# A change to a kernel

A Trainium2 kernel in raw Bass. Each change is traced through the code before it is run; then its result is given, and at the end why.

## The inputs

From the reference program:

~~~python
kernel_name = 'mk_decoder_postln_d1_seqx_r8_7bde76'
~~~

The reference program's inputs, by name, type and shape:

~~~text
x: float32 [8, 128, 512]
ctx_1024: float32 [8, 128, 128]
mask_SxS2_ff0: float32 [128, 128]
L0_attn_in_proj_w: float32 [18560, 512]
L0_attn_conv_w: float32 [10240, 1, 4]
L0_attn_conv_b: float32 [10240]
L0_attn_dt_bias: float32 [128]
L0_attn_A_log: float32 [128]
L0_attn_D: float32 [128]
L0_attn_norm_w: float32 [8192]
L0_attn_out_proj_w: float32 [512, 8192]
L0_ffn_W_gate: float16 [1792, 512]
L0_ffn_W_up: float16 [1792, 512]
L0_ffn_W_down: float16 [512, 1792]
~~~

## The kernel

This version passes the check below. Parts that the changes do not touch are left out, as marked.

~~~python
from contextlib import ExitStack
import numpy as np
import concourse.bass as bass
from concourse import mybir
F32 = mybir.dt.float32
F32R = mybir.dt.float32r
F16 = mybir.dt.float16
BF16 = mybir.dt.bfloat16
ALU = mybir.AluOpType
ACT = mybir.ActivationFunctionType
AX = mybir.AxisListType
P = 128
BATCH = 8
SEQ = 128
HID = 512
TOK = BATCH * SEQ
KD = HID // P
HALF = 512
HB = HALF // SEQ
HEADS = 128
HD = 64
GROUPS = 8
TILES = HEADS * HD // P
TPG = TILES // GROUPS
TPH = 4
TAPS = 4
EPS = 1e-5
NEVER = -3.0e38
WARM = 14
GATE0, HS0, B0, C0, DT0 = 0, TILES, 2 * TILES, 2 * TILES + GROUPS, 2 * TILES + 2 * GROUPS
PER = TPG + 1
STEPS = GROUPS * PER
def holds_bc(s):
    return s % PER == 0
def tile_at(s):
    return s - s // PER - 1
def conv_at(s):
    return 2 * s + 2 * ((s + PER - 1) // PER)
KV = 8
REP = 4
AD = 16
FF = 1792
MT = FF // P
CHUNKS = BATCH * KD
VW = 32
X2_STEPS = (27, 29, 31, 33)
FAR = 3.0e38
def build(nc, x_nat, x_t, w_in, conv_w, conv_b, dt_bias, a_log, d_skip, norm_w, w_out, ctx_nat, ctx_t, attn_mask,
          w_gate, w_up, w_down, out):
    cum_dram = nc.dram_tensor("cum_scratch", [HEADS + 2, 2, HALF], F32).ap()
    ctx = ExitStack()
    with ctx:
        def sem(name):
            return ctx.enter_context(nc.semaphore(name))
        def sb(name, shape, dt, stack=ctx):
            return stack.enter_context(nc.sbuf_tensor(name, shape, dt))
        def bank(name):
            return ctx.enter_context(nc.psum_tensor(name, [P, HALF], F32))
# ... lines 59 to 62 left out
        ps_y = [bank("ps_y0"), bank("ps_y1")]
        acc = sb("acc", [P, BATCH, HID], F32)
        ident = sb("ident", [P, P], F32)
        ones = sb("ones", [P, P], F32)
        s2 = ExitStack()
        def sb2(name, shape, dt):
            return sb(name, shape, dt, s2)
# ... lines 70 to 72 left out
        g_hi = sb2("g_hi", [P, TPH, TOK], F32R)
        g_lo = sb2("g_lo", [P, TPH, TOK], F32R)
# ... lines 75 to 87 left out
        neg_cum = sb2("neg_cum", [P, BATCH, HEADS], F32)
        cb = sb2("cb", [P, BATCH, SEQ], F32)
        sq_acc = sb2("sq_acc", [P, TOK], F32)
        sq_tmp = sb2("sq_tmp", [P, 2, HALF], F32)
        dt_tok = sb2("dt_tok", [P, BATCH, HEADS], F32)
        cw = sb2("cw", [P, TILES + 2 * GROUPS, TAPS], F32)
        cbias = sb2("cbias", [P, TILES + 2 * GROUPS], F32)
        d_col = sb2("d_col", [P, TILES], F32)
        nw = sb2("nw", [P, TILES], F32)
        dtb_col = sb2("dtb_col", [P, 1], F32)
        a_col = sb2("a_col", [P, 1], F32)
        rstd_g = sb2("rstd_g", [P, BATCH], F32)
        s2.close()
        s3 = ExitStack()
        def sb3(name, shape, dt):
            return sb(name, shape, dt, s3)
        k_rep = sb3("k_rep", [P, BATCH, KD, SEQ], F32)
        v_raw = sb3("v_raw", [P, BATCH, P], F32)
        v_ext = sb3("v_ext", [P, BATCH, KV, VW], F32)
        mask_sb = sb3("mask_sb", [P, SEQ], F32)
        kbd_mask = sb3("kbd_mask", [P, 2, REP], F32)
        k_bd0 = sb3("k_bd0", [P, REP, SEQ], F32)
        sb3("fill_x", [P, 376], F32)
        h_hi = sb3("h_hi", [P, MT, HALF], F32R)
        wd_sb = sb3("wd_sb", [P, MT, HID], F32R)
# ... lines 113 to 128 left out
        sb3("fill_w", [P, 752], F32)
        pr = [sb3(f"pr{i}", [P, 2 * REP, SEQ], F32) for i in range(2)] + [pr2]
        pr_t = [sb3(f"pr_t{i}", [P, 2, HALF], F32) for i in range(2)] + [pr_t2]
        wg_sb = sb3("wg_sb", [P, MT, HID], F16)
        wu_sb = sb3("wu_sb", [P, MT, HID], F16)
        x2_hi = sb3("x2_hi", [P, KD, TOK], F16)
        x2_lo = sb3("x2_lo", [P, KD, TOK], F16)
        s3.close()
        s4 = ExitStack()
        h_lo = sb("h_lo", [P, MT, HALF], F32R, s4)
        s4.close()
        S = {n: sem(n) for n in (
            "passed", "id_zero", "ident_ok", "ones_ok", "par_in", "x_in", "xt_in0", "xt_in1",
            "xt_in2", "xt_in3", "x_hi_ok", "x_lo_ok",
            "wdt_in", "wdt_hi", "wdt_lo", "ps_dt", "dt_act", "dt_dve", "a_exp", "dt_tr", "dt_tok_ok", "cum_out",
            "cum_tr", "neg_cum_ok",
            "cb_ps", "cb_sb",
            "w_in0", "w_in1", "w_hi_ok", "w_lo_ok", "hs_ps", "gate_ps", "c_ok", "tap",
            "silu_ok", "sg_ok", "tr_ok", "xdt_ok", "bc_in0", "bc_in1", "bc_ok", "causal", "exp_ok", "m_ok",
            "y_ps", "t_ok", "g_ok", "g_hi_ok", "g_lo_ok", "sq_ok", "sq_add", "wo_in0", "wo_in1", "wo_sc_ok", "wo_hi_ok", "wo_lo_ok",
            "o_ps", "gacc_ok", "ss_ps", "ss_part", "rstd_v", "rstd_root", "rstd_inv", "acc_ok",
            "k_in", "v_in", "m3_in", "m3_neg", "v_zero", "v_ones", "v_ok", "kbd_m", "kbd_ok",
            "st1", "mv1", "var1", "root1", "inv1", "x1_ok", "q_ps", "q_sb",
            "s_ps", "s_max", "p_exp", "pt_ps", "pt_a", "pt_v", "pv_ps", "pvs_ok", "back_ps", "rec_ok", "att_ok",
            "xa_ok", "st2", "mv2", "var2", "root2", "inv2", "x2_ok", "x2_tr", "x2_hi_ok", "x2_lo_ok",
            "wg_in", "wu_in", "wd_in0", "wd_in1", "wd_ok", "gate4_ps", "up4_ps", "sil_ok", "h_ok", "h_hi_ok", "h_lo_ok",
            "dn_ps", "r_ok", "st3", "mv3", "var3", "root3", "inv3", "y_ok", "y_st0", "y_st1",
        )}
        W_IN = [S["w_in0"], S["w_in1"]]
        BC_IN = [S["bc_in0"], S["bc_in1"]]
        WO_IN = [S["wo_in0"], S["wo_in1"]]
        WD_IN = [S["wd_in0"], S["wd_in1"]]
        Y_ST = [S["y_st0"], S["y_st1"]]
        XT_IN = [S[f"xt_in{k}"] for k in range(KD)]
        def need(eng, semaphore, value):
            if value > 0:
                eng.wait_ge(semaphore, value)
        def wait_alone(eng, semaphore, value):
            eng.wait_ge(semaphore, value)
            eng.sem_inc(S["passed"], 1)
        def half(ap, h):
            return ap[:, h * HB:(h + 1) * HB, :]
        def flat(ap):
            return ap.rearrange("p b s -> p (b s)")
        x_raw = g_acc[:, :, :].rearrange("p (k h) s -> p k (h s)", k=KD)
        dt_v, dt_u, dt_w, dt_l = (x_raw[:, k, :] for k in range(KD))
        def mm3(eng, ps, whi, wlo, xhi, xlo, k, n):
            eng.matmul(ps, whi, xhi, start=(k == 0), stop=False)
            eng.matmul(ps, whi, xlo, start=False, stop=False)
            return eng.matmul(ps, wlo, xhi, start=False, stop=(k == n - 1))
        def project(eng, ps, slot, sub, h, ks=range(KD)):
            t0, t1 = h * HALF, (h + 1) * HALF
            for k in ks:
                ins = mm3(eng, ps[:, :], w_hi[slot][:, sub, k, :], w_lo[slot][:, sub, k, :],
                          x_hi[:, k, t0:t1], x_lo[:, k, t0:t1], k, KD)
            return ins
        def tap_ap(ps, h, j):
            src = ps[:, :].rearrange("p (b s) -> p b s", s=SEQ)[:, :, 0:SEQ - j]
            return src, conv[h][:, :, j:SEQ]
        S_PS = (ps_hs, ps_dec)
        LAST_PS = ps_hs + ps_gate + ps_dec + ps_gate
        PV_PS = ps_y[0]
        BACK_PS = ps_y[1]
# ... lines 192 to 194 left out
            def w_tile(dst, e):
                return sp.dma_start(dst, w_in[e])
            def w_load(s):
                if holds_bc(s):
                    tiles = (B0 + s // PER, C0 + s // PER)
                else:
                    tiles = (HS0 + tile_at(s), GATE0 + tile_at(s))
                for sub in range(2):
                    w_tile(w_raw[s % 2][:, sub], tiles[sub]).then_inc(W_IN[s % 2], 16)
            def cum_load(t, bh):
                src = cum_dram[2 * t:2 * t + 2, bh, :].unsqueeze(0).broadcast_to([P, 2, HALF])
                sp.dma_start(cum_bc[bh][:, :, :], src).then_inc(BC_IN[bh], 16)
# ... lines 207 to 267 left out
        def _(pool):
            gp = nc.gpsimd
            gp.memset(ident[:, :], 0.0).then_inc(S["id_zero"], 1)
            gp.memset(ones[:, :], 1.0).then_inc(S["ones_ok"], 1)
            pool.wait_ge(S["id_zero"], 1)
            gp.affine_select(out=ident[:, :], in_=ident[:, :], compare_op=ALU.not_equal, fill=1.0, base=0,
                             pattern=[[-1, P]], channel_multiplier=1).then_inc(S["ident_ok"], 1)
            def w_lo_part(slot, subs):
                return gp.tensor_tensor(w_lo[slot][:, subs], w_raw[slot][:, subs],
                                        w_hi[slot][:, subs].bitcast(F32), ALU.subtract)
            def split(s):
                slot = s % 2
                wait_alone(pool, W_IN[slot], 32 * (s // 2) + 32)
                if s >= 2:
                    pool.wait_ge(S["gate_ps"], 2 * s - 2)
                gp.tensor_copy(w_hi[slot][:, :], w_raw[slot][:, :]).then_inc(S["w_hi_ok"], 1)
                pool.wait_ge(S["w_hi_ok"], s + 1)
                w_lo_part(slot, slice(0, 2)).then_inc(S["w_lo_ok"], 1)
            def keep_causal(t, bh):
                wait_alone(pool, BC_IN[bh], 16 * t + 16)
                part = cum_bc[bh][:, :, :].rearrange("p e (b s) -> p (e b) s", s=SEQ)
                gp.affine_select(out=part, in_=part, compare_op=ALU.is_ge, fill=NEVER, base=0,
                                 pattern=[[0, 2 * HB], [1, SEQ]], channel_multiplier=-1).then_inc(S["causal"], 1)
            def differences(t, bh):
                if t == 0:
                    pool.wait_ge(S["neg_cum_ok"], bh + 1)
                pool.wait_ge(S["causal"], 2 * t + bh + 1)
                part = cum_bc[bh][:, :, :].rearrange("p e (b s) -> p e b s", s=SEQ)
                start = half(neg_cum, bh)[:, :, 2 * t:2 * t + 2].rearrange("p b e -> p e b").unsqueeze(3)
                gp.tensor_tensor(part, part, start.broadcast_to([P, 2, HB, SEQ]), ALU.add).then_inc(S["bc_ok"], 1)
            def add_square(t, bh):
                wait_alone(pool, S["sq_ok"], 2 * t + bh + 1)
                part = sq_acc[:, bh * HALF:(bh + 1) * HALF]
                if t % TPG == 0:
                    if t:
                        wait_alone(pool, S["ss_ps"], t // TPG)
                    gp.tensor_copy(part, sq_tmp[:, bh, :]).then_inc(S["sq_add"], 1)
                else:
                    pool.wait_ge(S["sq_add"], 2 * t + bh - 1)
                    gp.tensor_tensor(part, part, sq_tmp[:, bh, :], ALU.add).then_inc(S["sq_add"], 1)
            pool.wait_ge(S["wdt_hi"], 1)
            w_lo_part(1, slice(0, 1)).then_inc(S["wdt_lo"], 1)
            pool.wait_ge(S["w_lo_ok"], 1)
            pool.wait_ge(S["ps_dt"], 2)
            split(1)
            split(2)
            for bh in range(2):
                keep_causal(0, bh)
                differences(0, bh)
            split(3)
            for s in range(STEPS):
                if 2 <= s < STEPS - 2:
                    split(s + 2)
                if holds_bc(s):
                    if s:
                        add_square(tile_at(s - 1), 0)
                        add_square(tile_at(s - 1), 1)
                    continue
                t = tile_at(s)
                j = t % TPH
                if t % TPG:
                    add_square(t - 1, 0)
                    add_square(t - 1, 1)
                if t + 1 < TILES:
                    for bh in range(2):
                        keep_causal(t + 1, bh)
                        differences(t + 1, bh)
                if j == 0 and t:
                    wait_alone(pool, S["o_ps"], BATCH * (t // TPH))
                wait_alone(pool, S["wo_sc_ok"], t + 1)
                gp.tensor_copy(wo_hi[:, j, :], wo_sc[:, t % 2, :]).then_inc(S["wo_hi_ok"], 1)
                pool.wait_ge(S["wo_hi_ok"], t + 1)
                gp.tensor_tensor(wo_lo[:, j, :], wo_sc[:, t % 2, :], wo_hi[:, j, :].bitcast(F32),
                                 ALU.subtract).then_inc(S["wo_lo_ok"], 1)
            pool.wait_ge(S["gate_ps"], 2 * STEPS)
            gp.memset(v_ext[:, :, :, :], 0.0).then_inc(S["v_zero"], 1)
            gp.affine_select(out=kbd_mask[:, :, :], in_=ones[:, 0:2 * REP].rearrange("p (a b) -> p a b", a=2),
                             compare_op=ALU.is_ge, fill=0.0, base=0, pattern=[[-64, 2], [-AD, REP]],
                             channel_multiplier=1).then_inc(S["kbd_m"], 1)
            pool.wait_ge(S["kbd_m"], 1)
            gp.affine_select(out=kbd_mask[:, :, :], in_=kbd_mask[:, :, :],
                             compare_op=ALU.is_ge, fill=0.0, base=AD - 1, pattern=[[64, 2], [AD, REP]],
                             channel_multiplier=-1).then_inc(S["kbd_m"], 1)
            pool.wait_ge(S["kbd_m"], 2)
            gp.tensor_tensor(kbd_mask[:, 0, :], kbd_mask[:, 0, :], kbd_mask[:, 1, :], ALU.add).then_inc(S["kbd_m"], 1)
            pool.wait_ge(S["v_zero"], 1)
            gp.memset(v_ext[:, :, :, AD:AD + 1], 1.0).then_inc(S["v_ones"], 1)
            pool.wait_ge(S["v_ones"], 1)
            wait_alone(pool, S["v_in"], 16)
            gp.tensor_copy(v_ext[:, :, :, 0:AD], v_raw[:, :, :].rearrange("p b (g d) -> p b g d", d=AD))\
                .then_inc(S["v_ok"], 1)
            pool.wait_ge(S["kbd_m"], 3)
            pool.wait_ge(S["k_in"], 16 * 2 * REP)
            for i in range(CHUNKS):
                need(pool, S["s_ps"], 2 * i - 2)
                gp.tensor_tensor(k_bd[i % 2][:, :, :],
                                 k_rep[:, i // KD, i % KD, :].unsqueeze(1).broadcast_to([P, REP, SEQ]),
                                 kbd_mask[:, 0, :].unsqueeze(2).broadcast_to([P, REP, SEQ]),
                                 ALU.mult).then_inc(S["kbd_ok"], 1)
            pool.wait_ge(S["acc_ok"], BATCH * GROUPS)
            pool.wait_ge(S["o_ps"], 2 * BATCH * GROUPS)
            for m in range(MT):
                wait_alone(pool, WD_IN[m % 2], 16 * (m // 2) + 16)
                gp.tensor_copy(wd_sb[:, m, :], wd_raw[:, m % 2, :]).then_inc(S["wd_ok"], 1)
        @block.scalar
        def _(act):
# ... lines 374 to 393 left out
            def conv_channels(s, sub):
                if holds_bc(s):
                    return TILES + (0, GROUPS)[sub] + s // PER
                return tile_at(s)
            def first_tap(s, sub, h):
                c = conv_at(s) + 2 * sub + h
                need(act, S["silu_ok"], c - 1)
                if sub:
                    act.wait_ge(S["gate_ps"], 2 * s + h + 1)
                else:
                    act.wait_ge(S["hs_ps"], 2 * s + h + 1)
                at = conv_channels(s, sub)
                sc.activation(flat(conv[h][:, :, :]), (ps_hs, ps_gate)[sub][h][:, :], ACT.Identity,
                              bias=cbias[:, at:at + 1], scale=cw[:, at, TAPS - 1:TAPS]).then_inc(S["c_ok"], 1)
            def slot_free(s, h):
                if s < 2:
                    return
                if holds_bc(s - 2):
                    act.wait_ge(S["cb_ps"], 2 * ((s - 2) // PER) + 2)
                else:
                    act.wait_ge(S["g_ok"], 2 * tile_at(s - 2) + h + 1)
            def silu(s, sub, h):
                c = conv_at(s) + 2 * sub + h
                slot_free(s, h)
                act.wait_ge(S["tap"], 3 * c + 3)
                sc.activation(half((hs, sg)[sub][s % 2], h), conv[h][:, :, :], ACT.Silu).then_inc(S["silu_ok"], 1)
            def gate(s, h):
                slot_free(s, h)
                act.wait_ge(S["gate_ps"], 2 * s + h + 1)
                sc.activation(flat(half(sg[s % 2], h)), ps_gate[h][:, :], ACT.Silu).then_inc(S["sg_ok"], 1)
            def decay(t, q):
                bh, e = q // 2, q % 2
                if e == 0:
                    act.wait_ge(S["bc_ok"], 2 * t + bh + 1)
                if t % TPG == 0 and bh == 0:
                    act.wait_ge(S["cb_sb"], 2 * (t // TPG) + e + 1)
                need(act, S["m_ok"], 4 * t + q - 1)
                sc.activation(ps_dec[e][:, :], cum_bc[bh][:, e, :], ACT.Exp).then_inc(S["exp_ok"], 1)
            def squares(t, bh):
                act.wait_ge(S["g_ok"], 2 * t + bh + 1)
                sc.activation(g_hi[:, t % TPH, bh * HALF:(bh + 1) * HALF], ps_y[bh][:, :], ACT.Copy)\
                    .then_inc(S["g_hi_ok"], 1)
                need(act, S["sq_add"], 2 * t + bh - 1)
                sc.activation(sq_tmp[:, bh, :], ps_y[bh][:, :], ACT.Square).then_inc(S["sq_ok"], 1)
            def root_group(g):
                act.wait_ge(S["rstd_v"], g + 1)
                sc.activation(rstd_g[:, :], rstd_g[:, :], ACT.Sqrt).then_inc(S["rstd_root"], 1)
# ... lines 441 to 449 left out
            def scale_out(t):
                act.wait_ge(WO_IN[t % 2], 16 * (t // 2) + 16)
                need(act, S["wo_lo_ok"], t - 1)
                sc.activation(wo_sc[:, t % 2, :], wo_raw[:, t % 2, :], ACT.Copy, scale=nw[:, t:t + 1])\
                    .then_inc(S["wo_sc_ok"], 1)
            for s in range(STEPS):
                more = s + 1 < STEPS
                if s == 0:
# ... lines 458 to 466 left out
                    for h in range(2):
                        act.wait_ge(S["cum_tr"], h + 1)
                        sc.activation(half(neg_cum, h), ps_y[h][:, :].rearrange("p (b h) -> p b h", b=HB), ACT.Copy,
                                      scale=-1.0).then_inc(S["neg_cum_ok"], 1)
                    silu(1, 0, 1)
                    gate(1, 1)
                    continue
                if holds_bc(s):
                    squares(tile_at(s - 1), 0)
                    first_tap(s + 1, 0, 0)
                    squares(tile_at(s - 1), 1)
                    first_tap(s + 1, 0, 1)
                    for h in range(2):
                        silu(s + 1, 0, h)
                        gate(s + 1, h)
                    continue
                t = tile_at(s)
                inner = t % TPG > 0
                if t and not inner:
                    root_group(t // TPG - 1)
                decay(t, 0)
                decay(t, 1)
                if inner:
                    squares(t - 1, 0)
                decay(t, 2)
                if more:
                    first_tap(s + 1, 0, 0)
                if inner:
                    squares(t - 1, 1)
                decay(t, 3)
                if not more:
# ... lines 498 to 517 left out
            act.wait_ge(S["gate_ps"], 2 * STEPS)
            def root(stage, n, cols):
                act.wait_ge(S[f"var{stage}"], n + 1)
                part = rstd[stage - 1][:, cols]
                sc.activation(part, part, ACT.Sqrt).then_inc(S[f"root{stage}"], 1)
            def keep_queries(b):
                act.wait_ge(S["q_ps"], b + 1)
                need(act, S["s_ps"], 2 * KD * (b - 1))
                sc.activation(q_t[b % 2][:, :, :].rearrange("p k s -> p (k s)"), BACK_PS[:, :], ACT.Copy,
                              scale=-AD ** -0.5).then_inc(S["q_sb"], 1)
            def exponentials(i, par):
                act.wait_ge(S["s_max"], 2 * i + par + 1)
                for r in range(REP):
                    n = par * REP + r
                    e = sc.activation(pr[i % 3][:, n, :], pr[i % 3][:, n, :], ACT.Exp, scale=-1.0,
                                      bias=neg_max[:, i % 3, n:n + 1])
                e.then_inc(S["p_exp"], 1)
            def keep_turned(i):
                act.wait_ge(S["pt_ps"], 2 * i + 1)
                need(act, S["pv_ps"], 2 * (i - 3) + 2)
                sc.activation(pr_t[i % 3][:, 0, :], ps_gate[0][:, :], ACT.Copy).then_inc(S["pt_a"], 1)
            def keep_values(n):
                act.wait_ge(S["pv_ps"], 4 * n + 4)
                need(act, S["back_ps"], n - 1)
                sc.activation(pvs[n % 2][:, :], PV_PS[:, :], ACT.Copy).then_inc(S["pvs_ok"], 1)
            def x2_high(b, ps):
                act.wait_ge(S["x2_tr"], b + 1)
                sc.activation(x2_hi[:, :, b * SEQ:(b + 1) * SEQ], ps[:, :].rearrange("p (k s) -> p k s", k=KD),
                              ACT.Copy).then_inc(S["x2_hi_ok"], 1)
# ... lines 547 to 565 left out
            def hidden(hf, m):
                i = hf * MT + m
                act.wait_ge(S["gate4_ps"], i + 1)
                need(act, S["h_ok"], i - 1)
                sc.activation(sil[:, i % 2, :], ps_hs[i % 2][:, :], ACT.Silu).then_inc(S["sil_ok"], 1)
                act.wait_ge(S["h_ok"], i + 1)
                sc.activation(h_hi[:, m, :], h_f[:, i % 2, :], ACT.Copy).then_inc(S["h_hi_ok"], 1)
# ... lines 573 to 584 left out
        def _(dve):
# ... lines 586 to 593 left out
            def taps(s, sub, h):
                c = conv_at(s) + 2 * sub + h
                at = TILES + (0, GROUPS)[sub] + s // PER if holds_bc(s) else tile_at(s)
                dve.wait_ge(S["c_ok"], c + 1)
                for n in range(1, TAPS):
                    src, dst = tap_ap((ps_hs, ps_gate)[sub][h], h, n)
                    if n > 1:
                        dve.wait_ge(S["tap"], 3 * c + n - 1)
                    v.scalar_tensor_tensor(out=dst, in0=src, scalar=cw[:, at, TAPS - 1 - n:TAPS - n], in1=dst,
                                           op0=ALU.mult, op1=ALU.add).then_inc(S["tap"], 1)
            def keep_cb(g, bh):
                dve.wait_ge(S["cb_ps"], 2 * g + bh + 1)
                need(dve, S["m_ok"], 4 * TPG * g)
                v.tensor_copy(flat(half(cb, bh)), ps_dec[bh][:, :]).then_inc(S["cb_sb"], 1)
            def add_group(g, b):
                need(dve, S["acc_ok"], BATCH * (g - 1) + b + 1)
                v.scalar_tensor_tensor(out=acc[:, b, :], in0=g_acc[:, b, :], scalar=rstd_g[:, b:b + 1],
                                       in1=acc[:, b, :], op0=ALU.mult, op1=ALU.add).then_inc(S["acc_ok"], 1)
            def invert_group(g):
                dve.wait_ge(S["rstd_root"], g + 1)
                v.reciprocal(rstd_g[:, :], rstd_g[:, :]).then_inc(S["rstd_inv"], 1)
                dve.wait_ge(S["rstd_inv"], g + 1)
            def scale_dt(t, r):
                dve.wait_ge(S["tr_ok"], 2 * t + r + 1)
                if t == 0:
                    dve.wait_ge(S["dt_tok_ok"], r + 1)
                v.tensor_tensor(
                    half(xdt, r).rearrange("p b (e d) -> p b e d", e=2),
                    ps_gate[r][:, :].rearrange("p (b e d) -> p b e d", b=HB, e=2),
                    half(dt_tok, r)[:, :, 2 * t:2 * t + 2].unsqueeze(3).broadcast_to([P, HB, 2, HD]),
                    ALU.mult).then_inc(S["xdt_ok"], 1)
            def decay(t, q):
                dve.wait_ge(S["exp_ok"], 4 * t + q + 1)
                v.tensor_tensor(flat(m_sb[:, q]), ps_dec[q % 2][:, :], flat(half(cb, q // 2)), ALU.mult)\
                    .then_inc(S["m_ok"], 1)
            def combine(t, bh):
                slot = (t + t // TPG + 1) % 2
                dve.wait_ge(S["y_ps"], 2 * t + bh + 1)
                y = ps_y[bh][:, :]
                v.scalar_tensor_tensor(out=y, in0=flat(half(hs[slot], bh)), scalar=d_col[:, t:t + 1], in1=y,
                                       op0=ALU.mult, op1=ALU.add).then_inc(S["t_ok"], 1)
                dve.wait_ge(S["t_ok"], 2 * t + bh + 1)
                dve.wait_ge(S["sg_ok"], 2 * t + bh + 1)
                v.tensor_tensor(y, y, flat(half(sg[slot], bh)), ALU.mult).then_inc(S["g_ok"], 1)
            def g_low(t, bh):
                dve.wait_ge(S["g_hi_ok"], 2 * t + bh + 1)
                dve.wait_ge(S["sq_ok"], 2 * t + bh + 1)
                cols = slice(bh * HALF, (bh + 1) * HALF)
                v.tensor_tensor(g_lo[:, t % TPH, cols], ps_y[bh][:, :], g_hi[:, t % TPH, cols].bitcast(F32),
                                ALU.subtract).then_inc(S["g_lo_ok"], 1)
            dve.wait_ge(S["dt_act"], 3)
            v.tensor_scalar(dt_w, dt_u, 1.0, None, ALU.add).then_inc(S["dt_dve"], 1)
            dve.wait_ge(S["dt_dve"], 1)
            v.scalar_tensor_tensor(out=dt_u, in0=dt_w, scalar=-1.0, in1=dt_u, op0=ALU.add, op1=ALU.subtract)\
# ... lines 648 to 650 left out
            dve.wait_ge(S["dt_act"], 6)
            v.tensor_tensor(dt_l, dt_l, dt_u, ALU.subtract).then_inc(S["dt_dve"], 1)
            dve.wait_ge(S["dt_dve"], 3)
            v.scalar_tensor_tensor(out=dt_v, in0=dt_v, scalar=0.0, in1=dt_l, op0=ALU.max, op1=ALU.add)\
# ... lines 655 to 659 left out
            taps(0, 1, 1)
            dve.wait_ge(S["a_exp"], 1)
            v.tensor_scalar(a_col[:, :], a_col[:, :], -1.0, None, ALU.mult).then_inc(S["dt_dve"], 1)
            dve.wait_ge(S["dt_dve"], 6)
            v.tensor_scalar(dt_u, dt_v, a_col[:, 0:1], None, ALU.mult).then_inc(S["dt_dve"], 1)
            dve.wait_ge(S["dt_dve"], 7)
            dve.wait_ge(S["ones_ok"], 1)
            for b in range(BATCH):
                s0, s1 = b * SEQ, (b + 1) * SEQ
                v.tensor_tensor_scan(dt_w[:, s0:s1], ones[:, :], dt_u[:, s0:s1], 0.0, ALU.mult, ALU.add)\
                    .then_inc(S["dt_dve"], 1)
            dve.wait_ge(S["x_in"], 16)
            def keep_products(t):
                first = t % TPG < TPH
                g = t // TPG
                if first and g:
                    invert_group(g - 1)
                for b in range(BATCH):
                    if first and g:
                        add_group(g - 1, b)
                        dve.wait_ge(S["acc_ok"], BATCH * (g - 1) + b + 1)
                    n = BATCH * (t // TPH) + b
                    dve.wait_ge(S["o_ps"], n + 1)
                    need(dve, S["gacc_ok"], n)
                    ps = ps_hs[b % 2][:, :]
                    if first:
                        v.tensor_copy(g_acc[:, b, :], ps).then_inc(S["gacc_ok"], 1)
                    else:
                        v.tensor_tensor(g_acc[:, b, :], g_acc[:, b, :], ps, ALU.add).then_inc(S["gacc_ok"], 1)
            for s in range(STEPS):
                more = s + 1 < STEPS
                if holds_bc(s):
                    g = s // PER
                    t = tile_at(s - 1)
                    if s:
                        combine(t, 0)
                        combine(t, 1)
                    taps(s + 1, 0, 0)
                    if s:
                        g_low(t, 0)
                    taps(s + 1, 0, 1)
                    if s:
                        g_low(t, 1)
                        keep_products(t)
                        dve.wait_ge(S["ss_ps"], g)
                        v.tensor_scalar(rstd_g[:, :], ps_y[0][:, 0:BATCH], 1.0 / (TPG * P), EPS, ALU.mult, ALU.add)\
                            .then_inc(S["rstd_v"], 1)
                    keep_cb(g, 0)
                    keep_cb(g, 1)
                    continue
                t = tile_at(s)
                inner = t % TPG > 0
                if not more:
                    combine(t - 1, 0)
                    decay(t, 0)
                    combine(t - 1, 1)
                elif inner:
                    combine(t - 1, 0)
                    combine(t - 1, 1)
                else:
                    dve.wait_ge(S["cb_sb"], 2 * (t // TPG) + 2)
                if more and t:
                    decay(t, 0)
# ... lines 723 to 727 left out
                    decay(t, 2)
                    g_low(t - 1, 1)
                    decay(t, 3)
                    continue
                scale_dt(t, 1)
                if t == 0:
                    decay(t, 0)
                decay(t, 1)
                taps(s + 1, 0, 0)
                decay(t, 2)
                taps(s + 1, 0, 1)
                decay(t, 3)
                if inner:
                    g_low(t - 1, 0)
                    g_low(t - 1, 1)
                if holds_bc(s + 1):
                    taps(s + 1, 1, 0)
                    taps(s + 1, 1, 1)
                if inner and t % TPH == 0:
                    keep_products(t - 1)
            combine(TILES - 1, 0)
            combine(TILES - 1, 1)
            g_low(TILES - 1, 0)
            g_low(TILES - 1, 1)
            def row_stats(stage, b):
                v.bn_stats(stats[stage - 1][:, b, :], acc[:, b, :]).then_inc(S[f"st{stage}"], 1)
                dve.wait_ge(S[f"st{stage}"], b + 1)
                v.bn_aggr(mv[stage - 1][:, b, :], stats[stage - 1][:, b, :]).then_inc(S[f"mv{stage}"], 1)
            def variances(stage, n, cols):
                dve.wait_ge(S[f"mv{stage}"], cols.stop)
                v.tensor_scalar(rstd[stage - 1][:, cols], mv[stage - 1][:, cols, 1], EPS, None, ALU.add)\
                    .then_inc(S[f"var{stage}"], 1)
            def inverses(stage, n, cols):
                dve.wait_ge(S[f"root{stage}"], n + 1)
                v.reciprocal(rstd[stage - 1][:, cols], rstd[stage - 1][:, cols]).then_inc(S[f"inv{stage}"], 1)
                dve.wait_ge(S[f"inv{stage}"], n + 1)
            def normed(stage, b, dst):
                return v.tensor_scalar(dst, acc[:, b, :], mv[stage - 1][:, b, 0:1], rstd[stage - 1][:, b:b + 1],
                                       ALU.subtract, ALU.mult)
# ... lines 767 to 770 left out
            def first_part(b):
                add_group(GROUPS - 1, b)
            def second_part(b):
                dve.wait_ge(S["o_ps"], BATCH * (2 * GROUPS - 1) + b + 1)
                dve.wait_ge(S["acc_ok"], BATCH * (GROUPS - 1) + b + 1)
                v.scalar_tensor_tensor(out=acc[:, b, :], in0=LAST_PS[b][:, :], scalar=rstd_g[:, b:b + 1],
                                       in1=acc[:, b, :], op0=ALU.mult, op1=ALU.add).then_inc(S["gacc_ok"], 1)
            def first_stats(b):
                dve.wait_ge(S["gacc_ok"], BATCH * (2 * GROUPS - 1) + b + 1)
                row_stats(1, b)
            dve.wait_ge(S["ss_ps"], GROUPS)
            v.tensor_scalar(rstd_g[:, :], ps_y[0][:, 0:BATCH], 1.0 / (TPG * P), EPS, ALU.mult, ALU.add)\
                .then_inc(S["ss_part"], 1)
            dve.wait_ge(S["ss_part"], 1)
            v.scalar_tensor_tensor(out=rstd_g[:, :], in0=ps_y[0][:, BATCH:2 * BATCH], scalar=1.0 / (TPG * P),
                                   in1=rstd_g[:, :], op0=ALU.mult, op1=ALU.add).then_inc(S["rstd_v"], 1)
# ... lines 787 to 815 left out
            def masked(i, par):
                dve.wait_ge(S["s_ps"], 2 * i + par + 1)
                need(dve, S["pt_ps"], 2 * (i - 3) + par + 1)
                for r in range(REP):
                    n = par * REP + r
                    last = v.tensor_tensor_reduce(
                        out=pr[i % 3][:, n, :], in0=S_PS[i % 2][par][:, r * SEQ:(r + 1) * SEQ], in1=mask_sb[:, :],
                        scale=1.0, scalar=FAR, op0=ALU.add, op1=ALU.min, accum_out=neg_max[:, i % 3, n:n + 1])
                last.then_inc(S["s_max"], 1)
            def keep_turned(i):
                dve.wait_ge(S["pt_ps"], 2 * i + 2)
                need(dve, S["pv_ps"], 2 * (i - 3) + 2)
                v.tensor_copy(pr_t[i % 3][:, 1, :], ps_gate[1][:, :]).then_inc(S["pt_v"], 1)
            def attended(b, o):
                n = 2 * b + o
                heads = BACK_PS[:, :].rearrange("p (r j d) -> p r j d", r=REP, d=VW)
                dve.wait_ge(S["back_ps"], n + 1)
                v.reciprocal(rec[:, o], heads[:, :, :, AD:AD + 1]).then_inc(S["rec_ok"], 1)
                dve.wait_ge(S["rec_ok"], n + 1)
                need(dve, S["xa_ok"], n - 1)
                v.tensor_tensor(att[:, o, :].rearrange("p (j r d) -> p r j d", r=REP, d=AD), heads[:, :, :, 0:AD],
                                rec[:, o].broadcast_to([P, REP, REP, AD]), ALU.mult).then_inc(S["att_ok"], 1)
                dve.wait_ge(S["att_ok"], n + 1)
                cols = slice(o * 256, (o + 1) * 256)
                v.tensor_tensor(acc[:, b, cols], acc[:, b, cols], att[:, o, :], ALU.add).then_inc(S["xa_ok"], 1)
            def batch_done(b):
                attended(b, 1)
                dve.wait_ge(S["xa_ok"], 2 * b + 2)
                row_stats(2, b)
            def x2_low(b, ps):
                dve.wait_ge(S["x2_hi_ok"], b + 1)
                cols = slice(b * SEQ, (b + 1) * SEQ)
                v.tensor_tensor(x2_lo[:, :, cols], ps[:, :].rearrange("p (k s) -> p k s", k=KD), x2_hi[:, :, cols],
                                ALU.subtract).then_inc(S["x2_lo_ok"], 1)
# ... lines 850 to 917 left out
        def _(pe):
            def heads(s, h):
                project(pe, ps_hs[h], s % 2, 0, h).then_inc(S["hs_ps"], 1)
            def gates(s, h):
                project(pe, ps_gate[h], s % 2, 1, h).then_inc(S["gate_ps"], 1)
            def free_hs(s):
                pe.wait_ge(S["tap"], 3 if s == 0 else 3 * conv_at(s) + 6)
            def free_gate(s, h):
                if holds_bc(s):
                    pe.wait_ge(S["tap"], 3 * (conv_at(s) + 2 + h) + 3)
                elif h == 0:
                    pe.wait_ge(S["xdt_ok"], 2 * tile_at(s) + 2)
            def cb_products(s):
                g = s // PER
                for bh in range(2):
                    pe.wait_ge(S["silu_ok"], conv_at(s) + 2 + bh + 1)
                    need(pe, S["m_ok"], 4 * TPG * g)
                    for b in range(bh * HB, (bh + 1) * HB):
                        mm = pe.matmul(ps_dec[bh][:, (b % HB) * SEQ:(b % HB + 1) * SEQ], hs[s % 2][:, b, :],
                                       sg[s % 2][:, b, :], start=True, stop=True)
                    mm.then_inc(S["cb_ps"], 1)
            def turn_all(src, done):
                for h in range(2):
                    for b in range(HB):
                        at = (h * HB + b) * SEQ
                        mm = pe.transpose(ps_y[h][:, b * P:(b + 1) * P], src[:, at:at + SEQ], ident[:, :])
                    mm.then_inc(S[done], 1)
            def transposes(s):
                t = tile_at(s)
                pe.wait_ge(S["silu_ok"], conv_at(s) + 2)
                pe.wait_ge(S["sg_ok"], 2 * t + 2)
                for r in range(2):
                    for b in range(HB):
                        mm = pe.transpose(ps_gate[r][:, b * P:(b + 1) * P], hs[s % 2][:, r * HB + b, :], ident[:, :])
                    mm.then_inc(S["tr_ok"], 1)
            def outputs(t, bh):
                pe.wait_ge(S["m_ok"], 4 * t + 2 * bh + 2)
# ... lines 955 to 959 left out
                    need(pe, S["g_lo_ok"], 2 * t)
                for b in range(HB):
                    for e in range(2):
                        mm = pe.matmul(ps_y[bh][e * HD:(e + 1) * HD, b * SEQ:(b + 1) * SEQ],
                                       xdt[:, bh * HB + b, e * HD:(e + 1) * HD], m_sb[:, 2 * bh + e, b, :],
                                       start=True, stop=True)
                mm.then_inc(S["y_ps"], 1)
            def out_products(b, j, ps):
                cols = slice(b * SEQ, (b + 1) * SEQ)
                pe.matmul(ps, g_hi[:, j, cols], wo_hi[:, j, :], start=(j == 0), stop=False)
                pe.matmul(ps, g_hi[:, j, cols], wo_lo[:, j, :], start=False, stop=False)
                return pe.matmul(ps, g_lo[:, j, cols], wo_hi[:, j, :], start=False, stop=(j == TPH - 1))
            def square_sums(t):
                pe.wait_ge(S["sq_add"], 2 * t + 2)
                for b in range(BATCH):
                    mm = pe.matmul(ps_y[0][:, b:b + 1], sq_acc[:, b * SEQ:(b + 1) * SEQ], ones[:, 0:1],
                                   start=True, stop=True)
                mm.then_inc(S["ss_ps"], 1)
            pe.wait_ge(S["ones_ok"], 1)
            for n in range(WARM):
                pe.matmul(ps_dec[1][:, 0:P], ones[:, :], ones[:, :], start=True, stop=True)
            pe.wait_ge(S["wdt_lo"], 1)
            for k in range(KD):
                pe.wait_ge(S["x_lo_ok"], k + 1)
                for h in range(2):
                    mm = project(pe, ps_y[h], 1, 0, h, (k,))
                    if k == KD - 1:
                        mm.then_inc(S["ps_dt"], 1)
            pe.wait_ge(S["w_lo_ok"], 1)
            for h in range(2):
# ... lines 990 to 992 left out
            def group_products(t):
                done = BATCH * (t // TPH)
                pe.wait_ge(S["wo_lo_ok"], t + 1)
                for b in range(2):
                    for n in range(TPH - 1):
                        out_products(b, n, ps_hs[b][:, :])
                for b in range(BATCH):
                    ps = ps_hs[b % 2][:, :]
                    if b % HB == 0:
                        pe.wait_ge(S["g_lo_ok"], 2 * t + 1 + b // HB)
                    if b >= 2:
                        pe.wait_ge(S["gacc_ok"], done + b - 1)
                        for n in range(TPH - 1):
                            out_products(b, n, ps)
                    out_products(b, TPH - 1, ps).then_inc(S["o_ps"], 1)
            def last_products(batches, ns):
                for b in batches:
                    for n in ns:
                        mm = out_products(b, n, LAST_PS[b][:, :])
                        if n == TPH - 1:
                            mm.then_inc(S["o_ps"], 1)
            def earlier_squares(t):
                pe.wait_ge(S["sq_add"], 2 * t)
                pe.wait_ge(S["g_lo_ok"], 2 * t + 1)
                for b in range(BATCH):
                    pe.matmul(ps_y[0][:, b:b + 1], sq_acc[:, b * SEQ:(b + 1) * SEQ], ones[:, 0:1],
                              start=True, stop=True)
            def last_squares(t):
                pe.wait_ge(S["sq_ok"], 2 * t + 2)
                for b in range(BATCH):
                    mm = pe.matmul(ps_y[0][:, BATCH + b:BATCH + b + 1],
                                   sq_tmp[:, b // HB, (b % HB) * SEQ:(b % HB + 1) * SEQ], ones[:, 0:1],
                                   start=True, stop=True)
                mm.then_inc(S["ss_ps"], 1)
            for s in range(STEPS):
                more = s + 1 < STEPS
                t = tile_at(s)
                if more:
                    pe.wait_ge(S["w_lo_ok"], s + 2)
                    free_hs(s)
                    kept = t if holds_bc(s) or t % TPG == 0 else t - 1
                    need(pe, S["gacc_ok"], BATCH * (kept // TPH))
                    heads(s + 1, 0)
                    if s == 0:
                        pe.wait_ge(S["tap"], 6)
                    heads(s + 1, 1)
                    if s == 0:
                        pe.wait_ge(S["ident_ok"], 1)
                        pe.wait_ge(S["dt_act"], 5)
                        pe.wait_ge(S["dt_dve"], 5)
                        turn_all(dt_v, "dt_tr")
                        cb_products(s)
                    free_gate(s, 0)
                    gates(s + 1, 0)
                    if s == 0:
                        pe.wait_ge(S["dt_tok_ok"], 2)
                        pe.wait_ge(S["dt_dve"], 15)
                        turn_all(dt_w, "cum_tr")
                    free_gate(s, 1)
                    gates(s + 1, 1)
                if holds_bc(s):
                    if s:
                        free_hs(s + 1)
                        group_products(tile_at(s - 1))
                        square_sums(tile_at(s - 1))
                        cb_products(s)
                    transposes(s + 1)
                    continue
                if t % TPG == TPH:
                    free_hs(s + 1)
                    group_products(t - 1)
                if t == 0:
                    pe.wait_ge(S["neg_cum_ok"], 2)
                elif t % TPG == 0:
                    pe.wait_ge(S["rstd_v"], t // TPG)
                if not more:
                    break
# ... lines 1070 to 1091 left out
            def turn_queries(b):
                pe.wait_ge(S["x1_ok"], b + 1)
                if b >= 3:
                    pe.wait_ge(S["att_ok"], 2 * b - 5)
                else:
                    need(pe, S["q_sb"], b)
                for k in range(KD):
                    mm = pe.transpose(BACK_PS[:, k * P:(k + 1) * P], acc[:, b, k * P:(k + 1) * P], ident[:, :])
                mm.then_inc(S["q_ps"], 1)
            def scores(i):
                b, c = i // KD, i % KD
                pe.wait_ge(S["q_sb"], b + 1)
                pe.wait_ge(S["kbd_ok"], i + 1)
                need(pe, S["s_max"], 2 * (i - 2) + 2)
                for par in range(2):
                    rows = slice(64 * par, 64 * par + 64)
                    pe.matmul(S_PS[i % 2][par][:, :], q_t[b % 2][rows, c, :],
                              k_bd[i % 2][rows, :, :].rearrange("p r t -> p (r t)"), start=True, stop=True)\
                        .then_inc(S["s_ps"], 1)
            def turn_probs(i):
                for par in range(2):
                    pe.wait_ge(S["p_exp"], 2 * i + par + 1)
                    need(pe, S[("pt_a", "pt_v")[par]], i)
                    for r in range(REP):
                        mm = pe.transpose(ps_gate[par][:, r * SEQ:(r + 1) * SEQ], pr[i % 3][:, par * REP + r, :],
                                          ident[:, :])
                    mm.then_inc(S["pt_ps"], 1)
            def values(n):
                need(pe, S["pvs_ok"], n)
                pe.wait_ge(S["pt_a"], 2 * n + 2)
                pe.wait_ge(S["pt_v"], 2 * n + 2)
                b = n // 2
                for j in range(KD):
                    i = 2 * n + j // 2
                    pe.matmul(PV_PS[VW * j:VW * (j + 1), :], v_ext[:, b, KD * (n % 2) + j, :], pr_t[i % 3][:, j % 2, :],
                              start=True, stop=True).then_inc(S["pv_ps"], 1)
# ... lines 1128 to 1140 left out
            def turn_x2(b, ps):
                pe.wait_ge(S["x2_ok"], b + 1)
                for k in range(KD):
                    mm = pe.transpose(ps[:, k * P:(k + 1) * P], acc[:, b, k * P:(k + 1) * P], ident[:, :])
                mm.then_inc(S["x2_tr"], 1)
# ... lines 1146 to 1171 left out
            def hidden(hf, m):
                i = hf * MT + m
                for w, ps, done in ((wg_sb, ps_hs, "gate4_ps"), (wu_sb, ps_dec, "up4_ps")):
                    need(pe, S["h_ok"], i - 1)
                    for k in range(KD):
                        for part, x2 in enumerate((x2_hi, x2_lo)):
                            mm = pe.matmul(ps[i % 2][:, :], w[:, m, k * P:(k + 1) * P],
                                           x2[:, k, hf * HALF:(hf + 1) * HALF],
                                           start=(k == 0 and part == 0), stop=(k == KD - 1 and part == 1))
                    mm.then_inc(S[done], 1)
# ... lines 1182 to 1217 left out
def kernel(x, ctx_1024, mask_SxS2_ff0, L0_attn_in_proj_w, L0_attn_conv_w, L0_attn_conv_b, L0_attn_dt_bias, L0_attn_A_log,
# ... lines 1219 to 1221 left out
    def lay(a):
        return np.ascontiguousarray(a)
# ... lines 1224 to 1244 left out
    args = [nc.dram_tensor(name, a.shape, mybir.dt.from_np(a.dtype), kind="ExternalInput").ap()
            for name, a in arrays.items()]
    out = nc.dram_tensor("out", [BATCH, SEQ, HID], F32, kind="ExternalOutput").ap()
# ... lines 1248 to 1251 left out
~~~

## The check

Each version is built for the chip and then run in the instruction-level simulator with its race detector on. The run must end, and the outputs must be finite and agree with the reference within bounds. A version can fail by a data race, a semaphore race, a deadlock, NaN or inf, wrong values, a read of memory that it has not written, or a refusal by the build. The simulator fills memory that was never written with NaN and refuses most reads of bytes that still belong to an earlier tile. The race detector takes semaphore waits and drains, with what follows from them, as order. Queue order serves between TensorE's matmuls and transposes, except in the row-tile case below; on another engine it does not order a compute instruction's write after an earlier compute instruction's read, whatever the distance. It also counts as data races, when nothing orders them, two engines on one PSUM bank and 32-partition quadrant, reads included; two matmuls from different row tiles of one tiling mode into one bank and quadrant; and two Pool instructions in which different Q7 cores both read or both write the same 16 partitions, the cores being counted from each operand's start partition. A wait on an engine's compute instruction covers its earlier compute instructions. Most reads of SBUF or PSUM bytes last written under another tensor's name are refused, padding included.

## Change 1, to the kernel above

~~~diff
--- before.py
+++ after.py
@@ -97,6 +97,7 @@
         dtb_col = sb2("dtb_col", [P, 1], F32)
         a_col = sb2("a_col", [P, 1], F32)
         rstd_g = sb2("rstd_g", [P, BATCH], F32)
+        ones_r = sb2("ones_r", [P, P], F32R)
         s2.close()
         s3 = ExitStack()
         def sb3(name, shape, dt):
@@ -138,7 +139,7 @@
         h_lo = sb("h_lo", [P, MT, HALF], F32R, s4)
         s4.close()
         S = {n: sem(n) for n in (
-            "passed", "id_zero", "ident_ok", "ones_ok", "par_in", "x_in", "xt_in0", "xt_in1",
+            "passed", "id_zero", "ident_ok", "ones_ok", "ones_r_ok", "par_in", "x_in", "xt_in0", "xt_in1",
             "xt_in2", "xt_in3", "x_hi_ok", "x_lo_ok",
             "wdt_in", "wdt_hi", "wdt_lo", "ps_dt", "dt_act", "dt_dve", "a_exp", "dt_tr", "dt_tok_ok", "cum_out",
             "cum_tr", "neg_cum_ok",
@@ -146,7 +147,7 @@
             "w_in0", "w_in1", "w_hi_ok", "w_lo_ok", "hs_ps", "gate_ps", "c_ok", "tap",
             "silu_ok", "sg_ok", "tr_ok", "xdt_ok", "bc_in0", "bc_in1", "bc_ok", "causal", "exp_ok", "m_ok",
             "y_ps", "t_ok", "g_ok", "g_hi_ok", "g_lo_ok", "sq_ok", "sq_add", "wo_in0", "wo_in1", "wo_sc_ok", "wo_hi_ok", "wo_lo_ok",
-            "o_ps", "gacc_ok", "ss_ps", "ss_part", "rstd_v", "rstd_root", "rstd_inv", "acc_ok",
+            "o_ps", "gacc_ok", "ss_ps", "sqs_hi", "sqs_lo", "ss_diag", "ss_part", "rstd_v", "rstd_root", "rstd_inv", "acc_ok",
             "k_in", "v_in", "m3_in", "m3_neg", "v_zero", "v_ones", "v_ok", "kbd_m", "kbd_ok",
             "st1", "mv1", "var1", "root1", "inv1", "x1_ok", "q_ps", "q_sb",
             "s_ps", "s_max", "p_exp", "pt_ps", "pt_a", "pt_v", "pv_ps", "pvs_ok", "back_ps", "rec_ok", "att_ok",
@@ -305,6 +306,14 @@
                 else:
                     pool.wait_ge(S["sq_add"], 2 * t + bh - 1)
                     gp.tensor_tensor(part, part, sq_tmp[:, bh, :], ALU.add).then_inc(S["sq_add"], 1)
+            gp.tensor_copy(ones_r[:, :], ones[:, :]).then_inc(S["ones_r_ok"], 1)
+            def split_squares(g):
+                pool.wait_ge(S["sq_add"], 2 * TPG * (g + 1))
+                wait_alone(pool, S["o_ps"], 2 * BATCH * (g + 1))
+                gp.tensor_copy(g_hi[:, 0, :], sq_acc[:, :]).then_inc(S["sqs_hi"], 1)
+                pool.wait_ge(S["sqs_hi"], g + 1)
+                gp.tensor_tensor(g_lo[:, 0, :], sq_acc[:, :], g_hi[:, 0, :].bitcast(F32), ALU.subtract)\
+                    .then_inc(S["sqs_lo"], 1)
             pool.wait_ge(S["wdt_hi"], 1)
             w_lo_part(1, slice(0, 1)).then_inc(S["wdt_lo"], 1)
             pool.wait_ge(S["w_lo_ok"], 1)
@@ -322,6 +331,7 @@
                     if s:
                         add_square(tile_at(s - 1), 0)
                         add_square(tile_at(s - 1), 1)
+                        split_squares(s // PER - 1)
                     continue
                 t = tile_at(s)
                 j = t % TPH
@@ -482,7 +492,7 @@
                     continue
                 t = tile_at(s)
                 inner = t % TPG > 0
-                if t and not inner:
+                if t > 1 and t % TPG == 1:
                     root_group(t // TPG - 1)
                 decay(t, 0)
                 decay(t, 1)
@@ -669,6 +679,16 @@
                 v.tensor_tensor_scan(dt_w[:, s0:s1], ones[:, :], dt_u[:, s0:s1], 0.0, ALU.mult, ALU.add)\
                     .then_inc(S["dt_dve"], 1)
             dve.wait_ge(S["x_in"], 16)
+            def group_variance(g):
+                dve.wait_ge(S["ss_ps"], g)
+                for b in range(BATCH):
+                    cols = slice(b % HB * SEQ, (b % HB + 1) * SEQ)
+                    v.tensor_tensor_reduce(out=sq_tmp[:, 0, 0:SEQ], in0=ps_y[b // HB][:, cols], in1=ident[:, :],
+                                           scale=1.0, scalar=0.0, op0=ALU.mult, op1=ALU.add,
+                                           accum_out=rstd_g[:, b:b + 1]).then_inc(S["ss_diag"], 1)
+                dve.wait_ge(S["ss_diag"], BATCH * g)
+                v.tensor_scalar(rstd_g[:, :], rstd_g[:, :], 1.0 / (TPG * P), EPS, ALU.mult, ALU.add)\
+                    .then_inc(S["rstd_v"], 1)
             def keep_products(t):
                 first = t % TPG < TPH
                 g = t // TPG
@@ -701,9 +721,6 @@
                     if s:
                         g_low(t, 1)
                         keep_products(t)
-                        dve.wait_ge(S["ss_ps"], g)
-                        v.tensor_scalar(rstd_g[:, :], ps_y[0][:, 0:BATCH], 1.0 / (TPG * P), EPS, ALU.mult, ALU.add)\
-                            .then_inc(S["rstd_v"], 1)
                     keep_cb(g, 0)
                     keep_cb(g, 1)
                     continue
@@ -737,6 +754,8 @@
                 decay(t, 2)
                 taps(s + 1, 0, 1)
                 decay(t, 3)
+                if t and not inner:
+                    group_variance(t // TPG)
                 if inner:
                     g_low(t - 1, 0)
                     g_low(t - 1, 1)
@@ -969,11 +988,13 @@
                 pe.matmul(ps, g_hi[:, j, cols], wo_hi[:, j, :], start=(j == 0), stop=False)
                 pe.matmul(ps, g_hi[:, j, cols], wo_lo[:, j, :], start=False, stop=False)
                 return pe.matmul(ps, g_lo[:, j, cols], wo_hi[:, j, :], start=False, stop=(j == TPH - 1))
-            def square_sums(t):
-                pe.wait_ge(S["sq_add"], 2 * t + 2)
-                for b in range(BATCH):
-                    mm = pe.matmul(ps_y[0][:, b:b + 1], sq_acc[:, b * SEQ:(b + 1) * SEQ], ones[:, 0:1],
-                                   start=True, stop=True)
+            def square_sums(g):
+                pe.wait_ge(S["sqs_lo"], g + 1)
+                pe.wait_ge(S["ones_r_ok"], 1)
+                for h in range(2):
+                    cols = slice(h * HALF, (h + 1) * HALF)
+                    pe.matmul(ps_y[h][:, :], ones_r[:, :], g_hi[:, 0, cols], start=True, stop=False)
+                    mm = pe.matmul(ps_y[h][:, :], ones_r[:, :], g_lo[:, 0, cols], start=False, stop=True)
                 mm.then_inc(S["ss_ps"], 1)
             pe.wait_ge(S["ones_ok"], 1)
             for n in range(WARM):
@@ -1042,6 +1063,8 @@
                         pe.wait_ge(S["dt_dve"], 5)
                         turn_all(dt_v, "dt_tr")
                         cb_products(s)
+                    if t and t % TPG == 0 and not holds_bc(s):
+                        square_sums(t // TPG - 1)
                     free_gate(s, 0)
                     gates(s + 1, 0)
                     if s == 0:
@@ -1054,7 +1077,6 @@
                     if s:
                         free_hs(s + 1)
                         group_products(tile_at(s - 1))
-                        square_sums(tile_at(s - 1))
                         cb_products(s)
                     transposes(s + 1)
                     continue
~~~

### Trace

1. Hunks in order:
- `ones_r`, [128,128] F32R, 512 B per partition, is added at the end of the `s2` stack.
- Semaphores `ones_r_ok`, `sqs_hi`, `sqs_lo` and `ss_diag` are added.
- Pool: an opening copy `ones` -> `ones_r`; `split_squares(g)` puts `sq_acc` into `g_hi[:,0]`/`g_lo[:,0]`, called at group-boundary steps.
- ACT: `root_group` moves from t%8==0 to t%8==1.
- DVE: the old `ss_ps` wait and `rstd_g` write are removed; `group_variance(g)` is added after `decay(t, 3)`. It reads `ps_y[0..1]` and `ident`, and writes `sq_tmp[:,0,0:128]` and `rstd_g`.
- PE: `square_sums(g)` becomes four F32R matmuls into both `ps_y` banks, moved to the step with t%8==0, before `free_gate(s, 0)`.

2. Space. `ones_r` comes last in `s2`, so the earlier `s2` addresses stay. The growth is 512 B; the total cannot be formed because declarations are left out. The last read of `ones_r` is the g=6 sum. Late `s3` tensors may share its bytes; their loads are partly left out, and no conflict is shown.

3. The opening Pool copy. The Pool queue reads: `gp.memset(ident...)` inc `id_zero`; `gp.memset(ones[:, :], 1.0).then_inc(S["ones_ok"], 1)`; `pool.wait_ge(S["id_zero"], 1)`; affine_select into `ident`; then only function definitions; then `gp.tensor_copy(ones_r[:, :], ones[:, :])`. Does anything order the copy's read after the memset's write? The only wait is on `id_zero`, which belongs to the instruction before the `ones` memset, so it covers the `ident` memset alone. `ones_ok` is awaited by PE and DVE, not here by Pool. The affine_select in between completes no wait. So the read of `ones` is a same-engine read after write with no semaphore between. Both instructions start at partition 0, so the cores match. The Trainium skill's GPSIMD page warns about stale bytes written by a different core, which is not this case on silicon; but between two Pool compute instructions the check takes only semaphore waits and drains, with what follows from them, as order, and queue order does not serve. The pair is therefore unordered, on every schedule.

4. Do other same-engine pairs in the kernel carry a wait? `split` waits `w_hi_ok` before reading `w_hi`; `differences` waits `causal`; the `v_ext` ones memset waits `v_zero` after the zero memset, a write after a write. The later Pool read of `ones` for `kbd_mask` follows `gate_ps`, which comes from a PE that waited on `ones_ok`. The new copy has no such chain, so step 3 stands.

5. `split_squares(g)`, first call at s=9, g=0. `sq_add >= 16` covers tiles 0..7, two each. `o_ps >= 16` covers two group products of 8, at t=4 and s=9, so earlier PE reads of `g_hi`/`g_lo` slot 0 are finished. The subtract waits `sqs_hi >= 1`. At s=63, g=6 the needs are 112 and 112, which match. Shapes are [128,1024] on both sides.

6. Deadlock over that wait? At s=9 Pool has issued `split(11)` and the add_squares before blocking, and the causal work for tile 8 was done at s=8. PE reaches `group_products(7)` needing `wo_lo_ok` 8, from Pool at s=8, and `g_lo_ok` from DVE. DVE passes `keep_products(7)` and then waits for `cb_ps`, which PE gives without Pool. At s=10 PE needs `w_lo_ok` 12: `split(11)` gave it. It then waits `sqs_lo >= 1`, which Pool can reach. No cycle there.

7. The moved sum and its readers. `square_sums(0)` overwrites both `ps_y` banks. `group_products(7)` had waited `g_lo_ok` 15 and 16, and `g_low` waits `sq_ok`, so the ACT and DVE reads are closed. DVE reads the banks after `ss_ps >= g`. PE's next write follows `pe.wait_ge(S["rstd_v"], t // TPG)`, given after `group_variance`. What DVE needs before that, `hs_ps` for s+1, `tr_ok` and `exp_ok`, comes from PE work before that wait or from ACT. ACT's `root_group` is now at t=9, after `decay` of tile 8, so it does not block DVE ahead of `rstd_v`.

8. Reuse of `g_hi[:,0]`. The next writer is `squares(8, ...)`, which waits `g_ok` 17, hence `y_ps`, hence PE instructions after `square_sums`. `g_low(8, ...)` follows `g_hi_ok`. `sq_acc` for the next group waits `ss_ps`, which follows `sqs_lo`. All close.

9. Arithmetic. An all-ones stationary operand gives each token's column sum on every partition; multiplying by `ident` and reducing picks token p on partition p, for batch b in bank b//4. `ss_diag` is 8 per call, so `BATCH * g` is exact for g=1..7. High plus low parts keep precision. DVE's view of `ident` follows PE's `ident_ok` wait through `ss_ps`. Values look right.

10. `group_variance` scratch. Pool's earlier read of `sq_tmp` is behind `sqs_lo`; ACT's next write is behind `g_ok` 17, given by a later DVE instruction. But the eight reduces all write `out=sq_tmp[:, 0, 0:SEQ]`, while the only `ss_diag` wait stands after the loop. Does anything order b=1's write after b=0's? Nothing printed does; each pair is an unordered write after write on VectorE. This is a second race, at s=10. The `rstd_g` columns are distinct, and the tensor_scalar waits for all eight.

11. Weighing: the sums, counters and moved waits hold together. The first fault met is at the start of the Pool queue: the copy into `ones_r` reads `ones` with its memset uncovered by any wait. It is certain and comes before the DVE scratch overwrites. A data race is expected; the residual doubt is whether the detector lets same-core queue order pass for both pairs.

Verdict before the run: it fails with a data race (chance of passing: 8 in 100).

### Result

The version failed with a data race.

~~~text
RaceCondition: Single-core race (core 0)
READ(ones) without proper synchronization with prior op WRITE(ones) which is Pool instruction #6, but this READ is only synchronized with Pool instructions through #5.
Prior Instruction I-727 :  PL Memset out=[dt.float32@ones_set:[[128, 128], [1, 128]]] mode=Const constant=1065353216  update:S[ones_ok]++1
Current Instruction I-732 :  PL TensorCopy out=[dt.float32r@ones_r_set:[[128, 128], [1, 128]]] in=[dt.float32@ones_set:[[128, 128], [1, 128]]]  update:S[ones_r_ok]++1
~~~

## Trying a fix

Step 3 found this fault: I-732, the new copy into `ones_r`, reads `ones` from I-727, Pool instruction #6, while the `id_zero` wait covers only #5. A Pool wait on `ones_ok` must precede that copy. Step 10's repeated scratch write is the same slip; separate `sq_tmp` columns remove it.

~~~diff
--- before.py
+++ after.py
@@ -307,4 +307,5 @@
                     pool.wait_ge(S["sq_add"], 2 * t + bh - 1)
                     gp.tensor_tensor(part, part, sq_tmp[:, bh, :], ALU.add).then_inc(S["sq_add"], 1)
+            pool.wait_ge(S["ones_ok"], 1)
             gp.tensor_copy(ones_r[:, :], ones[:, :]).then_inc(S["ones_r_ok"], 1)
             def split_squares(g):
@@ -684,5 +685,5 @@
                 for b in range(BATCH):
                     cols = slice(b % HB * SEQ, (b % HB + 1) * SEQ)
-                    v.tensor_tensor_reduce(out=sq_tmp[:, 0, 0:SEQ], in0=ps_y[b // HB][:, cols], in1=ident[:, :],
+                    v.tensor_tensor_reduce(out=sq_tmp[:, b // HB, cols], in0=ps_y[b // HB][:, cols], in1=ident[:, :],
                                            scale=1.0, scalar=0.0, op0=ALU.mult, op1=ALU.add,
                                            accum_out=rstd_g[:, b:b + 1]).then_inc(S["ss_diag"], 1)
~~~

The memset itself raises `ones_ok`, so the wait orders the copy and cannot block. The eight reduces fill 8 × 128 = 1024 distinct columns of `sq_tmp`; Pool's reads of both halves precede `ss_ps`, and ACT's next writes wait for a later `g_ok`. No new space is taken. The remaining doubt is whether a late `s3` load, left out of the print, reaches the bytes of `ones_r` before its last read. Chance of passing: 77 in 100.

The patched version passed the check.

The pass confirms that a Pool wait on `ones_ok` closes the reported race, and that nothing behind it fails the check; the patched version was not run on a chip. It cures the fault with the one missing order and gives up no part of the change. The `sq_tmp` columns remove a real overlap, but no run tested that hunk alone, so it is not proven that the check needed it.

## Why change 1 failed

The rule comes from the check: waits and drains make order, and Pool's queue order does not. Before the change, Pool's later read of `ones` was protected by its wait on `gate_ps`.

For a chip the matter is unclear: each Q7 core reads partitions it wrote itself, and the stale read measured on the Trainium skill's GPSIMD page concerns a different core's partitions.

The trace in hindsight. The forecast before the run was right, and by the real cause: step 3 decided it. The result settles the doubt left in step 11 for this pair only.

Step 10's second fault was never reported by a run. The failing version stopped at the first race, and the patched version has eight disjoint ranges, so whether the detector would refuse the shared scratch stays open.

Step 2 left the space total and the late tensors' addresses to left-out lines; the patched version's pass shows no conflict there.

To carry over. When a change adds a Pool instruction that reads a buffer Pool itself wrote, check that between them stands a Pool drain, or a wait that cannot pass before that write or a later Pool compute instruction has completed, whether on its own semaphore or through other engines that waited on it; a wait that covers only the instruction just before the write is not enough.
